# A change to a kernel

A Trainium2 kernel in raw Bass. Each change is traced through the code before it is run; then its result is given, and at the end why.

## The inputs

The reference program's inputs, by name, type and shape:

~~~text
x: float32 [6250, 256]
src: int32 [100000]
dst: int32 [100000]
L0_gnn_W1: float32 [6, 256, 256]
L0_gnn_b1: float32 [6, 256]
L0_gnn_g1: float32 [6, 256]
L0_gnn_be1: float32 [6, 256]
L0_gnn_W2: float32 [6, 256, 256]
L0_gnn_b2: float32 [6, 256]
L0_gnn_g2: float32 [6, 256]
L0_gnn_be2: float32 [6, 256]
L0_mix_kln_weight: float32 [8, 1, 32]
L0_mix_kln_bias: float32 [8, 1, 32]
L0_mix_vln_weight: float32 [8, 1, 32]
L0_mix_vln_bias: float32 [8, 1, 32]
L0_ffn_Wr: float32 [256, 8]
L0_ffn_br: float32 [8]
L0_ffn_W1: float32 [8, 256, 256]
L0_ffn_b1: float32 [8, 256]
L0_ffn_g1: float32 [8, 256]
L0_ffn_be1: float32 [8, 256]
L0_ffn_m1: float32 [8, 256]
L0_ffn_v1: float32 [8, 256]
L0_ffn_W2: float32 [8, 256, 256]
L0_ffn_b2: float32 [8, 256]
L0_ffn_g2: float32 [8, 256]
L0_ffn_be2: float32 [8, 256]
L0_ffn_m2: float32 [8, 256]
L0_ffn_v2: float32 [8, 256]
L0_ffn_Wo: float32 [8, 256, 256]
L0_ffn_bo: float32 [8, 256]
~~~

## The kernel

This version passes the check below. Parts that the changes do not touch are left out, as marked.

~~~python
import concourse.bass as bass
from concourse import mybir
from contextlib import ExitStack
P = 128
LANES = 16
def gps_layer(nc, N, E, x, src, dst, dst_next, base, gnn_w1, gnn_w2, gnn_par, mix_par, ffn_w, ffn_par, ffn_wr, ffn_br,
              ffn_bo, out):
    fp32, i32 = mybir.dt.float32, mybir.dt.int32
    bf16, i16, u8, f32r = mybir.dt.bfloat16, mybir.dt.int16, mybir.dt.uint8, mybir.dt.float32r
    ALU, ACT, AX = mybir.AluOpType, mybir.ActivationFunctionType, mybir.AxisListType
    D = gnn_w1.shape[3]
    FB = D // P
# ... lines 13 to 16 left out
    NT = (N + P - 1) // P
    NP = NT * P
    CT = 7
    NC = NT // CT
# ... lines 21 to 23 left out
    TA, TB = 4, 3
    NA, NB = TA * P, TB * P
    PAD = NP - N
    EJ = 4
    ET = src.shape[1]
    S = NC
# ... lines 30 to 36 stand in the diff
    NG = ET // GJ
    G0, G1 = ST // GJ, GS // GJ
    N1 = S * G1
    GPS = len(QS)
    NGR = S * GPS
    BJ = 2
    BW = 24
    BU = AT // BJ
    NBLD = S * BU
    BR = 3
    HB = [(0, 17), (17, 33), (33, 49)]
    BC = len(HB)
# ... lines 49 to 54 stand in the diff
    REAL = (E + P - 1) // P
    EPS_LN, EPS_BN, EPS_STD, EPS_FFN = 1e-5, 1e-5, 1e-5, 1e-3
    assert NC * CT == NT and S * ST == ET and TA + TB == CT and GS % GJ == 0 and ST % GJ == 0 and AT % BJ == 0
    assert PAD < HN and HN <= 512 and N - (NT - 1) * P > 0 and UW <= 512 and HB[-1][1] == NT
    assert all((b - a) * BW <= 512 for a, b in HB) and W1G > NDG and W1G + 2 * NC - 4 >= (S - 1) * G1 + QS[1] + 2
    assert all((b - a) * GJ <= 12 for a, b in zip(QS, QS[1:] + [G1]))
    y_table = nc.dram_tensor("y_table", (NP, D), fp32).ap()
    adjacency = nc.dram_tensor("adjacency", (S, NC, P, CT * UW), u8).ap()
    xn_cols = nc.dram_tensor("xn_cols", (P, FB, NP), fp32).ap()
    x_t = x.rearrange("(t p) f -> p t f", p=P)
    y_t = y_table.rearrange("(t p) f -> p t f", p=P)
    ds = bass.ds
    ctx = ExitStack()
    with ctx:
        def sb(name, shape, dt=fp32):
            return ctx.enter_context(nc.sbuf_tensor(name, shape, dt))
# ... lines 71 to 80 stand in the diff
        BIG = sb("BIG", [P, BIG_BYTES // 4])
        def at(start, size, dt=fp32):
            assert start + size <= BIG_BYTES
            a = BIG[:, start // 4:(start + size) // 4]
            return a if dt == fp32 else a.bitcast(dt)
        def f32r_at(name, shape, address):
            return nc.alloc_sbuf_tensor_at(name, shape, f32r, offset=address)
# ... lines 88 to 98 stand in the diff
        place = [0]
        def temp(n, dt=fp32, width=4):
            start, place[0] = place[0], place[0] + n * width
            return at(start, n * width, dt)
        dst_i, brow_i, dnx_i = (temp(ET, i32) for _ in range(3))
        dst_f, outside, brow_f, dnx_f, bad = (temp(ET) for _ in range(5))
        shi_i, slo_i = (temp(DT, i32) for _ in range(2))
        shi_f, rp, low_, fits = (temp(DT) for _ in range(4))
        gb_f, gmin_f, sb_f = temp(NG), temp(NG), temp(S)
        off_f, off_bad = temp(NBLD), temp(NBLD)
        xin = [temp(CT * D).rearrange("p (t f) -> p t f", f=D)]
        assert place[0] <= X_BYTES
        place[0] = YC_AT
        wide = temp(BR * BJ * NT * BW, bf16, 2).rearrange("p (i j n) -> p i j n", i=BR, j=BJ)
        assert place[0] <= YC_AT + YC_BYTES
        place[0] = YC_AT + YC_BYTES
        srcoh = temp(BR * BJ * P, bf16, 2).rearrange("p (i j n) -> p i j n", i=BR, j=BJ)
        key, slo = temp(DT), temp(DT)
        assert place[0] <= AC_AT
        place[0] = AC_AT
        xn2 = [temp(CT * D).rearrange("p (t f) -> p t f", f=D) for _ in range(2)]
        assert place[0] <= LD_AT
        place[0] = LD_AT
        xin.append(temp(CT * D).rearrange("p (t f) -> p t f", f=D))
# ... lines 123 to 135 stand in the diff
        h1T = G[:, 0:FB * CN].rearrange("p (b n) -> p b n", b=FB)
        h2T = G[:, FB * CN + X * D:2 * FB * CN + X * D].rearrange("p (b n) -> p b n", b=FB)
        bo_b = G[:, FB * CN:FB * CN + X * D].rearrange("p (e f) -> p e f", e=X)
        xn = G[:, 6144 - CT * D:6144].rearrange("p (t f) -> p t f", f=D)
        mixin = [G[:, i * FB * CN:(i + 1) * FB * CN].rearrange("p (b n) -> p b n", b=FB) for i in range(2)]
        mrow = G[:, 0:4 * D].rearrange("p (k f) -> p k f", k=4)
        mxc = [G[:, (4 + i) * D:(5 + i) * D] for i in range(2)]
        msq, msum, mvec = (G[:, (6 + i) * D:(7 + i) * D] for i in range(3))
        rel = sb("rel", [P, ET])
# ... lines 145 to 147 left out
        sb_i = sb("sb_i", [P, S], i32)
        off_i = sb("off_i", [P, NBLD], i32)
        step_i = sb("step_i", [P, NBLD], i32)
        idx = sb("idx", [P, ET], i32)
# ... lines 152 to 172 left out
        iota = sb("iota", [P, P])
        wstart_i = sb("wstart_i", [P, NT], i32)
        wstart = sb("wstart", [P, NT])
# ... lines 176 to 191 left out
        wmx = sb("wmx", [P, 3, NT])
        wgt = sb("wgt", [P, NT, X])
        bank = [ctx.enter_context(nc.psum_tensor(f"bank{i}", [P, 512], fp32)) for i in range(8)]
        s_const, s_w1, s_w2, s_wf = (sem(f"s_{n}") for n in ("const", "w1", "w2", "wf"))
        s_x = [sem(f"s_xc{c}") for c in range(NC)]
        s_bo, s_xt, s_mp, s_lix, s_out = (sem(f"s_{n}") for n in ("bo", "xt", "mp", "lix", "out"))
        s_xs = [sem(f"s_xs{i}") for i in range(2)]
# ... lines 199 to 204 stand in the diff
        s_stray = [sem(f"s_stray{i}") for i in range(EJ)]
        s_held = sem("s_held")
        s_pool, s_poolv, s_viol, s_prep, s_flag, s_fp, s_fpsq = (
            sem(f"s_{n}") for n in ("pool", "poolv", "viol", "prep", "flag", "fp", "fpsq"))
        s_ln, s_lnsq, s_xn, s_tr, s_zx, s_zero = (sem(f"s_{n}") for n in ("ln", "lnsq", "xn", "tr", "zx", "zero"))
        s_h, s_y, s_rcA, s_rcD = (sem(f"s_{n}") for n in ("h", "y", "rcA", "rcD"))
        s_oh, s_gh, s_gl, s_mmq, s_ev, s_gt, s_add = (sem(f"s_{n}") for n in ("oh", "gh", "gl", "mmq", "ev", "gt", "add"))
        s_sh, s_sl, s_ac, s_dn, s_dad = (sem(f"s_{n}") for n in ("sh", "sl", "ac", "dn", "dad"))
        s_am, s_doh, s_dmm, s_aev = (sem(f"s_{n}") for n in ("am", "doh", "dmm", "aev"))
        s_lr, s_loh, s_lmm, s_lev, s_ltr, s_ladd = (sem(f"s_{n}") for n in ("lr", "loh", "lmm", "lev", "ltr", "ladd"))
        s_mv, s_msq, s_kv, s_kvadd, s_ms, s_msum, s_mf, s_mm = (
            sem(f"s_{n}") for n in ("mv", "msq", "kv", "kvadd", "ms", "msum", "mf", "mm"))
        s_par, s_z1, s_z1e, s_bst, s_bn, s_bnsq, s_bnr, s_a1, s_z2, s_z2e = (
            sem(f"s_{n}") for n in ("par", "z1", "z1e", "bst", "bn", "bnsq", "bnr", "a1", "z2", "z2e"))
        s_h6, s_ftr, s_x2, s_logit, s_lgd, s_wv, s_wexp, s_fh, s_fe, s_fo, s_fb, s_fa = (
            sem(f"s_{n}") for n in ("h6", "ftr", "x2", "logit", "lgd", "wv", "wexp", "fh", "fe", "fo", "fb", "fa"))
        block = ctx.enter_context(nc.Block())
        def hold(eng, s, value):
            eng.wait_ge(s, value)
            eng.sem_inc(s_held, 1)
# ... lines 225 to 233 left out
        SLOT_USES = [(N1 - q + RQ - 1) // RQ for q in range(RQ)]
        LAND_USES = [(NBLK - k + NL - 1) // NL for k in range(NL)]
        def first_layer(l):
            return isinstance(l, int) and l == 0
        def tile_of(n):
            return n // G1 * ST + n % G1 * GJ
        GROUPS = [(u * G1 + a, u * G1 + b - 1) for u in range(S) for a, b in zip(QS, QS[1:] + [G1])]
        GROUP_OF = [g for g, (a, b) in enumerate(GROUPS) for _ in range(a, b + 1)]
        def ends_group(n):
            return GROUP_OF[n] if 0 <= n < N1 and GROUPS[GROUP_OF[n]][1] == n else None
        CHUNKS = [4, 5, 6, 0, 1, 2, 3]
        def row_buffer(pos):
            return CHUNKS[pos % NRB] % NRB
        def stored(l, c):
            return ((l - 1) * len(range(c % NRB, NC, NRB)) + c // NRB + 1) * LANES
        def loaded(l, pos):
            i = row_buffer(pos)
            first = [p for p in range(NC) if row_buffer(p) == i]
            if first_layer(l):
# ... lines 253 to 260 stand in the diff
            if first_layer(l):
                return range(0)
            m = 2 * NBLK - PRE
            return range(PRE + min(n, NDG) * m // NDG, PRE + min(n + 1, NDG) * m // NDG)
        def builds_at(n):
            return range(min(n, N1 - 1) * NBLD // (N1 - 1), min(n + 1, N1 - 1) * NBLD // (N1 - 1))
        def w1_at(l, n):
            x_ = n - W1G
            return x_ if not first_layer(l) and 0 <= x_ < HALVES - 2 else None
        def pair_tiles(m):
            return 2 if m < YP - 1 else CT - 2 * (YP - 1)
        def group_bank(g):
            return bank[4 + g % 2]
        def build_bank(B, c):
            return bank[((0, 1, 6), (2, 3, 7))[B % 2][c]]
        def half_cols(c, h):
            return c * CN + h * HN, c * CN + (h + 1) * HN
        def z1_bank(h, fo):
            return bank[2 * h + fo]
        @block.sync
        def _(sp):
# ... lines 282 to 284 left out
            loads = [(dst_i, dst), (dnx_i, dst_next),
                     (brow_i[:, 0:REAL], dst[0:1, 0:REAL].rearrange("a t -> (a t)").partition_broadcast(P)),
                     (idx[:, :], src),
# ... lines 288 to 292 left out
            assert len(loads) == N_CONST
# ... lines 294 to 297 left out
            def store_rows(l, c):
                hold(sp, s_rcA, (l - 1) * NC + c + 1)
                hold(sp, s_rcD, ((l - 1) * NC + c + 1) * (YP - 1))
                sp.dma_start(y_t[:, c * CT:(c + 1) * CT, :], Rb[c % NRB]).then_inc(s_yd[c % NRB], LANES)
# ... lines 302 to 310 left out
            def load_block(l, k):
# ... lines 312 to 315 left out
                sp.dma_start(Land[k % NL].rearrange("p t w -> p (t w)"), adjacency[k % S, CHUNKS[k // S]]
                             ).then_inc(s_ap[k % NL], LANES)
# ... lines 318 to 322 left out
            def stray_indices(l):
# ... lines 324 to 326 left out
                with sp.If(strays):
                    with sp.Fori(0, LG) as g:
                        sp.wait_ge(s_ladd, 1 + (l * LG + g) * NT)
# ... lines 330 to 344 left out
            sp.wait_ge(s_fl[1], S // 2 * LANES)
# ... lines 346 to 349 left out
            sp.wait_ge(s_fl[0], (S + 1) // 2 * LANES)
            load_block(0, NL - 1)
            sp.wait_ge(s_mmq, N1)
# ... lines 353 to 369 left out
            sp.wait_ge(s_mmq, L * N1)
            sp.wait_ge(s_dn, L * 2 * NBLK)
# ... lines 372 to 388 left out
            t0 = (NC - 1) * CT
            sp.dma_start(out[t0 * P:(NT - 1) * P, :].rearrange("(t p) f -> p t f", p=P),
                         Xrow[:, t0:NT - 1, :]).then_inc(s_out, LANES)
            sp.dma_start(out[(NT - 1) * P:N, :], Xrow[0:P - PAD, NT - 1, :]).then_inc(s_out, LANES)
            sp.wait_ge(s_out, (NC + 1) * LANES)
        @block.gpsimd
        def _(pool):
# ... lines 396 to 400 left out
            nc.gpsimd.iota(iota_i[:, :], [[1, P]], base=0, channel_multiplier=0).then_inc(s_pool, 1)
            nc.gpsimd.iota(wstart_i[:, :], [[P, NT]], base=0, channel_multiplier=0).then_inc(s_pool, 1)
            nc.gpsimd.iota(gmin_i[:, :], [[CN, S], [0, G0]], base=0, channel_multiplier=0).then_inc(s_pool, 1)
            nc.gpsimd.iota(iota16, [[1, NT * BW]], base=0, channel_multiplier=0).then_inc(s_pool, 1)
# ... lines 405 to 414 left out
                pool.wait_ge(s_pool, 11 + side)
            def mix_sums():
                for r in range(NT):
                    hold(pool, s_mv, (r + 1) * N_MV)
                    if r > 0:
# ... lines 420 to 436 stand in the diff
                strays = pool.value_load(flag[0:1, 0:1], min_val=0, max_val=ET * P)
                with pool.If(strays):
                    with pool.Fori(0, LG) as g:
                        pool.wait_ge(s_ladd, 1 + (l * LG + g) * NT)
# ... lines 441 to 447 stand in the diff
                if first_layer(l):
                    for i in range(2):
                        hold(pool, s_xs[i], (NC + 1 - i) // 2 * LANES)
                    hold(pool, s_const, N_CONST * LANES)
                else:
                    for c in range(NC - NRB, NC):
                        hold(pool, s_yd[c % NRB], stored(l, c))
                general_pass(l)
                for n in range(N1):
# ... lines 457 to 463 left out
        def _(pe):
            mm, tr = nc.tensor.matmul, nc.tensor.transpose
            def transposes(q, rows, free):
                for k in range(CT):
# ... lines 468 to 473 left out
                    for b in range(FB):
                        last = tr(bank[(4 if k < TA else 6) + b][:, i * P:(i + 1) * P],
                                  rows[:, k, b * P:(b + 1) * P], ident[:, :])
                    if k in (TA - 1, CT - 1):
                        last.then_inc(s_tr, 1)
            def rows_of_h(l):
                for c in range(NC):
                    pe.wait_ge(s_h, (l - 1) * NC + c + 1)
                    for m in range(YP):
                        if c > 0 and m == 0:
                            pe.wait_ge(s_rcA, (l - 1) * NC + c)
                        elif c > 0:
                            pe.wait_ge(s_rcD, ((l - 1) * NC + c - 1) * (YP - 1) + m)
                        for i in range(pair_tiles(m)):
                            t = c * CT + 2 * m + i
                            for b in range(FB):
                                last = tr(bank[m][:, i * D + b * P:i * D + (b + 1) * P],
                                          Zt[:, b, t * P:(t + 1) * P], ident[:, :])
                        last.then_inc(s_y, 1)
            def quad(l, n):
                g, q = GROUP_OF[n], n % 2
                first, last_ = (n == e for e in GROUPS[g])
# ... lines 496 to 513 stand in the diff
                for b in range(FB):
                    last = tr(group_bank(g)[:, b * P:(b + 1) * P], grow[:, g % 2, b * P:(b + 1) * P], ident[:, :])
                last.then_inc(s_gt, 1)
            def general_pass(l):
                strays = pe.value_load(flag[0:1, 0:1], min_val=0, max_val=ET * P)
                with pe.If(strays):
                    with pe.Fori(0, LG) as g:
                        for j in range(EJ):
                            hold(pe, s_stray[j], (l * LG + g + 1) * LANES)
                        with pe.Fori(0, NT) as w:
# ... lines 524 to 530 stand in the diff
                            for b in range(FB):
                                last = tr(bank[7][:, b * P:(b + 1) * P], grow[:, 0, b * P:(b + 1) * P], ident[:, :])
                            last.then_inc(s_ltr, 1)
                    hold(pe, s_ladd, 1 + (l + 1) * LG * NT)
            def build_adjacency(B):
                u, q, i = B // BU, B % BU, B % BR
                d = pe.value_load(step_i[0:1, B:B + 1], min_val=0, max_val=BW - 1) if q else None
                for c, (h0, h1) in enumerate(HB):
# ... lines 539 to 541 left out
                    for j in range(BJ):
                        if c == 0:
                            pe.wait_ge(s_doh, B * 2 * BJ + 2 * (j + 1))
                        last = mm(dest, srcoh[:, i, j, :], wide[:, i, j, h0 * BW:h1 * BW],
                                  start=(j == 0), stop=(j == BJ - 1))
                        if q and j == 0:
                            k = (B - 1) % BR
                            mm(dest.rearrange("p (h w) -> p h w", w=BW)[:, :, 0], srcoh[:, k, BJ - 1, :],
# ... lines 550 to 552 left out
            def mix_products(r):
# ... lines 554 to 556 left out
                for b in range(FB):
                    last = mm(bank[7][:, D + b * P:D + (b + 1) * P], mxc[r % 2][:, b * P:(b + 1) * P],
                              mxc[r % 2][:, b * P:(b + 1) * P], start=True, stop=True)
                last.then_inc(s_kv, 1)
            def mix_totals():
                pe.wait_ge(s_msum, NT)
                pe.wait_ge(s_kvadd, NT)
                pe.wait_ge(s_mp, LANES)
                mm(bank[7][:, 0:D], ones[:, :], msum, start=True, stop=True)
                for b in range(FB):
                    f = slice(b * P, (b + 1) * P)
                    mm(bank[7][:, D + b:D + b + 1], msum[:, f], ones[:, 0:1], start=True, stop=True)
                    for k in range(2):
                        last = mm(bank[7][:, D + (k + 1) * FB + b:D + (k + 1) * FB + b + 1], mrow[:, k, f],
                                  ident[:, 0:1], start=True, stop=True)
                last.then_inc(s_mf, 1)
            def dense_half(l, x_):
                k, h = x_ // 2, x_ % 2
                pos = k // S
                if h == 0:
                    if k % S == 0:
                        pe.wait_ge(s_sl, l * NC + pos + 1)
                    if k >= 2:
                        pe.wait_ge(s_dad, (l * NBLK + k - 1) * FB)
                pe.wait_ge(s_ac, l * 2 * NBLK + x_ + 1)
                for i in range(CA) if h == 0 else range(CA, CT):
# ... lines 583 to 589 stand in the diff
                n0, n1 = half_cols(c, h)
                if h == 0:
                    pe.wait_ge(s_add, l * NGR + ((c + 1) * GPS + 1 if c < NC - 1 else NGR))
                if x_ == 0:
                    pe.wait_ge(s_dad, (l + 1) * NBLK * FB)
                    hold(pe, s_w1, (l + 1) * LANES)
                if x_ >= 2:
                    pe.wait_ge(s_z1e, l * HALVES + x_ - 1)
                for fo in range(FB):
                    for b in range(FB):
                        last = mm(z1_bank(h, fo)[:, 0:HN], W1[:, b, fo * P:(fo + 1) * P], Zt[:, b, n0:n1],
                                  start=(b == 0), stop=(b == FB - 1))
                    last.then_inc(s_z1, 1)
            def gather_stage(l):
# ... lines 604 to 606 left out
                for n in range(N1):
                    quad(l, n)
                    if first_layer(l):
# ... lines 610 to 618 left out
                if first_layer(l):
                    for k in range(NBLK):
# ... lines 621 to 624 left out
                    mix_products(NBLK - 1)
                    mix_totals()
                for x_ in range(0 if first_layer(l) else HALVES - 2, HALVES):
                    w1_half(l, x_)
            def w2_stage(l):
                hold(pe, s_w2, (l + 1) * LANES)
# ... lines 631 to 651 left out
            mm(bank[7][:, 0:2], ones[:, :], n_bad[:, :], start=True, stop=True).then_inc(s_viol, 1)
            pe.wait_ge(s_prep, N_PREP)
            mm(bank[7][:, 0:1], ones[:, :], n_out[:, :], start=True, stop=True).then_inc(s_prep, 1)
# ... lines 655 to 730 left out
        def _(act):
# ... lines 732 to 736 left out
            def evict_transposed(q, c, free):
                for a, (n, off, b0) in enumerate(((NA, 0, 4), (NB, NA, 6))):
                    act.wait_ge(s_tr, q * 2 + a + 1)
                    free(a)
                    for b in range(FB):
                        last = nc.scalar.copy(Zt[:, b, c * CN + off:c * CN + off + n], bank[b0 + b][:, 0:n])
# ... lines 743 to 749 left out
            def rows_of_h(l):
                affine(0, ACT.Relu, s_h)
                for c in range(NC):
                    if c >= NRB:
                        act.wait_ge(s_yd[c % NRB], stored(l, c - NRB))
                    act.wait_ge(s_y, ((l - 1) * NC + c) * YP + 1)
                    nc.scalar.copy(Rb[c % NRB][:, 0:2, :], bank[0][:, 0:2 * D].rearrange("p (t f) -> p t f", f=D)
# ... lines 757 to 759 left out
            def high_terms(l, pos):
                if pos >= 2:
                    act.wait_ge(s_dn, l * 2 * NBLK + (pos - 1) * 2 * S)
                if first_layer(l) or pos >= NRB:
                    act.wait_ge(s_rl[row_buffer(pos)], loaded(l, pos))
                else:
                    act.wait_ge(s_rcA, (l - 1) * NC + CHUNKS[pos] + 1)
# ... lines 767 to 784 stand in the diff
                act.wait_ge(s_z1, (l * HALVES + x_ + 1) * FB)
                for fo in range(FB):
                    last = nc.scalar.copy(Zt[:, fo, n0:n1], z1_bank(h, fo)[:, 0:HN])
                last.then_inc(s_z1e, 1)
            def bn_sqrt(n):
                act.wait_ge(s_bn, n * N_BN + FB + 1)
                af(bsd[:, :], bve[:, :], ACT.Sqrt).then_inc(s_bnsq, 1)
            def w2_stage(l):
                def evict(c):
                    for h in range(2):
                        n0, n1 = half_cols(c, h)
                        act.wait_ge(s_z2, (l * HALVES + 2 * c + h + 1) * FB)
                        for fo in range(FB):
                            last = nc.scalar.copy(Zt[:, fo, n0:n1], bank[2 * h + fo][:, 0:HN])
# ... lines 799 to 811 left out
            def clear_block(u):
                if u >= 2:
                    act.wait_ge(s_fl[u % 2], u // 2 * LANES)
                nc.scalar.copy(Aclear[u % 2], zero[:, 0:1].broadcast_to([P, NT * UW // 4])).then_inc(s_am, 1)
            def move_adjacency(B):
                u, q = B // BU, B % BU
                off = act.value_load(off_i[0:1, B:B + 1], min_val=0, max_val=UW - BW)
                if q == 0:
                    act.wait_ge(s_am, u + 1)
                for c, (h0, h1) in enumerate(HB):
# ... lines 822 to 824 left out
                    nc.scalar.copy(Abuf[u % 2][:, h0:h1, ds(off, BW)], build_bank(B, c)[:, 0:(h1 - h0) * BW].rearrange(
                        "p (h w) -> p h w", w=BW)).then_inc(s_aev, 1)
            def store_block(u):
                act.wait_ge(s_aev, (u + 1) * BU * BC)
                act.dma_start(adjacency[u].rearrange("c p w -> p c w"),
                              Abuf[u % 2].rearrange("p (c t) w -> p c (t w)", c=NC)).then_inc(s_fl[u % 2], LANES)
# ... lines 831 to 894 left out
            with act.Fori(0, NC) as c:
                for e in range(X):
                    for second, buf in enumerate((h1T, h2T)):
                        for h in range(2):
                            for fo in range(FB):
                                act.wait_ge(s_fh, (c * X + e) * 8 + 4 * second + 2 * h + fo + 1)
                                af(buf[:, fo, h * HN:(h + 1) * HN], bank[2 * h + fo][:, 0:HN], ACT.Relu,
# ... lines 902 to 904 left out
        def _(dve):
            V = nc.vector
            tt, tsc, stt = V.tensor_tensor, V.tensor_scalar, V.scalar_tensor_tensor
            dve.sem_inc(s_ladd, 1)
            dve.sem_inc(s_fa, 2)
            def steps(s, start, total):
                n = [0]
                def step(ins):
                    n[0] += 1
                    assert n[0] <= total
                    ins.then_inc(s, 1)
                    hold(dve, s, start + n[0])
                return step
            def layer_norm(q, rows, dest, free):
                for k in range(CT):
                    V.bn_stats(lst[:, k, :], rows(k)).then_inc(s_ln, 1)
                for k in range(CT):
                    hold(dve, s_ln, q * N_LN + k + 1)
                    V.bn_aggr(lmv[:, k, :], lst[:, k, :]).then_inc(s_ln, 1)
                dve.wait_ge(s_ln, q * N_LN + 2 * CT)
                tsc(lve[:, :], lmv[:, :, 1], EPS_LN, None, ALU.add).then_inc(s_ln, 1)
# ... lines 926 to 929 left out
                for k in range(CT):
                    tsc(dest[:, k, :], rows(k), lmv[:, k, 0:1], lrs[:, k:k + 1], ALU.subtract,
                        ALU.mult).then_inc(s_xn, 1)
            def copy_rows(l, c):
                if c >= NRB:
                    dve.wait_ge(s_yd[c % NRB], stored(l, c - NRB))
                for m in range(1, YP):
                    n = pair_tiles(m)
                    dve.wait_ge(s_y, ((l - 1) * NC + c) * YP + m + 1)
                    V.tensor_copy(Rb[c % NRB][:, 2 * m:2 * m + n, :], bank[m][:, 0:n * D].rearrange(
                        "p (t f) -> p t f", f=D)).then_inc(s_rcD, 1)
            def low_terms(l, pos):
                dve.wait_ge(s_sh, l * NC + pos + 1)
                tt(Ych[pos % 2][:, :, 1, :], Rb[row_buffer(pos)], Ych[pos % 2][:, :, 0, :].bitcast(fp32),
# ... lines 944 to 958 stand in the diff
                    dve.wait_ge(s_dmm, (B - BR + 2) * BC)
                for j in range(BJ):
                    t = B * BJ + j
                    tsc(srcoh[:, i, j, :], iota16[:, 0:P], slo[:, t:t + 1], None, ALU.is_equal).then_inc(s_doh, 1)
                    tsc(wide[:, i, j, :], iota16[:, :], key[:, t:t + 1], None, ALU.is_equal).then_inc(s_doh, 1)
            def mix_tile(r):
                step = steps(s_mv, r * N_MV, N_MV)
                hv = lambda a: a.rearrange("p (h c) -> p h c", c=HC)
                hb = lambda a: a.unsqueeze(2).broadcast_to([P, HEADS, HC])
# ... lines 968 to 971 left out
                step(tsc(mh[:, 0, :], mh[:, 0, :], 1.0 / HC, None, ALU.mult))
# ... lines 973 to 975 left out
                step(tt(hv(x_), hv(xm), hb(mh[:, 0, :]), ALU.subtract))
                step(tt(msq, x_, x_, ALU.mult))
                step(V.tensor_reduce(mh[:, 1, :], hv(msq), AX.X, ALU.add))
                dve.wait_ge(s_msq, r + 1)
                step(tsc(mh[:, 3, :], mh[:, 2, :], EPS_STD, None, ALU.add))
                step(V.reciprocal(mh[:, 0, :], mh[:, 3, :]))
                step(tt(hv(x_), hv(x_), hb(mh[:, 0, :]), ALU.mult))
            def mix_matrix():
# ... lines 984 to 987 left out
                step(V.tensor_copy(mcol[:, :, :], bank[7][:, D:D + 3 * FB].rearrange("p (k b) -> p k b", b=FB)))
                step(tt(mvec, wv, bank[7][:, 0:D], ALU.mult))
                step(stt(mvec, bv, float(N), mvec, ALU.mult, ALU.add))
                for b in range(FB):
                    m, f = kvacc[:, b, :], slice(b * P, (b + 1) * P)
                    step(tt(m, m, wv[:, f], ALU.mult))
                    step(stt(m, bv[:, f], mcol[:, 0, b:b + 1], m, ALU.mult, ALU.add))
                    step(tsc(m, m, mcol[:, 1, b:b + 1], None, ALU.mult))
                    step(stt(m, mvec[:, f], mcol[:, 2, b:b + 1], m, ALU.mult, ALU.add))
                    step(tt(m, m, headmask[:, :], ALU.mult))
                for b in range(FB):
                    last = tt(kvacc[:, b, :], kvacc[:, b, :], ident[:, :], ALU.add)
                last.then_inc(s_mm, 1)
            def add_mix_products(r):
# ... lines 1002 to 1004 left out
                tt(kvacc[:, :, :], kvacc[:, :, :],
                   bank[7][:, D:2 * D].rearrange("p (b w) -> p b w", b=FB), ALU.add).then_inc(s_kvadd, 1)
            def group_rows(l, g):
                dve.wait_ge(s_mmq, l * N1 + GROUPS[g][1] + 1)
                if g >= 2:
                    dve.wait_ge(s_gt, l * NGR + g - 1)
                if first_layer(l):
                    V.tensor_copy(grow[:, g % 2, :], group_bank(g)[:, 0:D]).then_inc(s_ev, 1)
# ... lines 1013 to 1015 left out
            def add_group(l, g, dense):
# ... lines 1017 to 1021 left out
                if not first_layer(l):
                    dve.wait_ge(s_dad, l * NBLK * FB + dense)
# ... lines 1024 to 1026 left out
            def add_dense(l, k, groups):
                u = k % S
                first = dve.value_load(sb_i[0:1, u:u + 1], min_val=0, max_val=N - 1)
                dve.wait_ge(s_dn, l * 2 * NBLK + 2 * k + 2)
                if groups or not first_layer(l):
                    dve.wait_ge(s_add, l * NGR + groups)
                for b in range(FB):
                    if not (first_layer(l) and k == 0 and b == 0):
                        dve.wait_ge(s_dad, (l * NBLK + k) * FB + b)
                    win = Zt[:, b, ds(first, UW)]
                    tt(win, win, bank[2 * (k % 2) + b][:, 0:UW], ALU.add).then_inc(s_dad, 1)
# ... lines 1038 to 1044 left out
            def general_pass(l):
                strays = dve.value_load(flag[0:1, 0:1], min_val=0, max_val=ET * P)
                with dve.If(strays):
                    with dve.Fori(0, LG) as g:
                        with dve.Fori(0, NT) as w:
                            n = (l * LG + g) * NT + w
# ... lines 1051 to 1053 left out
                            V.tensor_tensor(onehotL, iota[:, :].unsqueeze(1).broadcast_to([P, EJ, P]),
                                            relL[:, :].unsqueeze(2).broadcast_to([P, EJ, P]),
                                            ALU.is_equal).then_inc(s_loh, 1)
                            dve.wait_ge(s_lmm, n + 1)
                            V.tensor_copy(grow[:, 0, :], bank[7][:, 0:D]).then_inc(s_lev, 1)
# ... lines 1059 to 1061 left out
                            tt(win, win, bank[7][:, 0:D].rearrange("p (b w) -> p b w", b=FB),
                               ALU.add).then_inc(s_ladd, 1)
                            dve.wait_ge(s_ladd, 1 + n + 1)
            def gather_stage(l):
                dense = [0]
                def after_half(x_, groups):
                    if x_ % 2:
                        add_dense(l, x_ // 2, groups)
                        dense[0] += FB
                        if x_ // 2 % S == 2 and x_ // 2 // S + 1 < NC:
                            low_terms(l, x_ // 2 // S + 1)
                if not first_layer(l):
                    low_terms(l, 0)
                general_pass(l)
# ... lines 1076 to 1087 stand in the diff
                        group_rows(l, ends_group(n - 1))
                    for x_ in halves_at(l, n - 1) if n > 0 else ():
                        after_half(x_, added)
                    if ends_group(n - 2) is not None:
                        add_group(l, ends_group(n - 2), dense[0])
# ... lines 1093 to 1098 left out
                if first_layer(l):
                    V.memset(msum, 0.0).then_inc(s_ms, 1)
                    low_terms(l, 0)
                    for k in range(NBLK):
# ... lines 1103 to 1106 left out
                    add_mix_products(NBLK - 1)
                    mix_matrix()
                for x_ in range(0 if first_layer(l) else HALVES - 2, HALVES):
                    z1_stats(l, x_)
            def bn_coefficients(n, o):
                hold(dve, s_bst, (n + 1) * FB * HALVES)
# ... lines 1113 to 1115 left out
                step(tsc(bve[:, :], bmv[:, :, 1], EPS_BN, None, ALU.add))
                step(tt(bmu[:, :], bmv[:, :, 0], parl[:, o, :], ALU.add))
                step(tt(bmu[:, :], parl[:, o, :], bmu[:, :], ALU.subtract))
                dve.wait_ge(s_bnsq, n + 1)
                step(V.reciprocal(brs[:, :], bsd[:, :]))
                step(tt(bsc[:, :], brs[:, :], parl[:, o + 1, :], ALU.mult))
                step(tt(bsh[:, :], bmu[:, :], bsc[:, :], ALU.mult))
                tt(bsh[:, :], bsh[:, :], parl[:, o + 2, :], ALU.add).then_inc(s_bnr, 1)
# ... lines 1124 to 1136 left out
            V.tensor_copy(iota[:, :], iota_i[:, :]).then_inc(s_poolv, 1)
# ... lines 1138 to 1214 left out
            V.tensor_copy(flag[:, :], bank[7][:, 0:1]).then_inc(s_flag, 1)
            for i in range(2):
                tsc(fsc[:, i, :, :], fpar[:, 5 * i + 4, :, :], EPS_FFN, None, ALU.add).then_inc(s_fp, 1)
# ... lines 1218 to 1224 left out
            for i in range(2):
                tt(fsh[:, i, :, :], fsh[:, i, :, :], fpar[:, 5 * i + 2, :, :], ALU.add).then_inc(s_fp, 1)
# ... lines 1227 to 1243 left out
            def rows_x2(c):
                dve.wait_ge(s_x[c], 2 * LANES)
                for k in range(CT):
                    T = c * CT + k
                    dve.wait_ge(s_ftr, T + 1)
                    tt(Xrow[:, T, :], Xrow[:, T, :], bank[T % 4][:, 0:D], ALU.add).then_inc(s_x2, 1)
# ... lines 1250 to 1255 left out
            def take_logits(c):
                dve.wait_ge(s_logit, c + 1)
                tt(wgt[:, c * CT:(c + 1) * CT, :], bank[7][:, NB:NB + CT * X].rearrange("p (t e) -> p t e", e=X),
                   br[:, :].unsqueeze(1).broadcast_to([P, CT, X]), ALU.add).then_inc(s_lgd, 1)
# ... lines 1260 to 1279 left out
            with dve.Fori(0, NC) as c:
                row = lambda k: Xrow[:, ds(c * CT + k, 1), :].rearrange("p t f -> p (t f)")
                for e in range(X):
# ... lines 1283 to 1287 left out
                    for k in range(CT):
                        dve.wait_ge(s_fb, S_ * CT + k + 1)
                        dve.wait_ge(s_fo, S_ * CT + k + 1)
                        stt(row(k), bank[4 + k % 4][:, 0:D], w(k), row(k), ALU.mult, ALU.add).then_inc(s_fa, 1)
def kernel(**inputs):
# ... lines 1293 to 1296 left out
    N, D = a["x"].shape
# ... lines 1298 to 1301 left out
    NP = -(-N // P) * P
    TILES = 16
    ET = -(-E // (P * TILES)) * TILES
# ... lines 1305 to 1343 left out
~~~

## The check

Each version is built for the chip and then run in the instruction-level simulator with its race detector on. The run must end, and the outputs must be finite and agree with the reference within bounds. A version can fail by a data race, a semaphore race, a deadlock, NaN or inf, wrong values, a read of memory that it has not written, or a refusal by the build. The simulator fills memory that was never written with NaN and refuses most reads of bytes that still belong to an earlier tile. The race detector takes semaphore waits and drains, with what follows from them, as order. Queue order serves between TensorE's matmuls and transposes, except in the row-tile case below; on another engine it does not order a compute instruction's write after an earlier compute instruction's read, whatever the distance. It also counts as data races, when nothing orders them, two engines on one PSUM bank and 32-partition quadrant, reads included; two matmuls from different row tiles of one tiling mode into one bank and quadrant; and two Pool instructions in which different Q7 cores both read or both write the same 16 partitions, the cores being counted from each operand's start partition. A wait on an engine's compute instruction covers its earlier compute instructions. Most reads of SBUF or PSUM bytes last written under another tensor's name are refused, padding included.

## Change 1, to the kernel above

~~~diff
--- before.py
+++ after.py
@@ -30,7 +30,7 @@
     ST = ET // S
     GJ = 4
     QS = [0, 3, 6, 9, 11]
-    RQ = 4
+    RQ, RQ0 = 4, 4
     AT = 60
     GS = ST - AT
     UW = 512
@@ -49,6 +49,7 @@
     DT = S * AT
     NBLK = NC * S
     CA = 4
+    NAC = 3
     NL = 3
     PRE, NDG, W1G = 6, 74, 75
     LG = ET // EJ
@@ -71,10 +72,10 @@
         def sem(name):
             return ctx.enter_context(nc.semaphore(name))
         X_BYTES, W_BYTES = NT * D * 4, 3 * X * FB * D * 4
-        YC_BYTES, AC_BYTES, LD_BYTES = CT * 2 * D * 4, CT * UW * 4, CT * UW
+        YC_BYTES, AC_BYTES, LD_BYTES = CT * 2 * D * 4, CA * UW * 4, CT * UW
         YC_AT = X_BYTES
         AC_AT = YC_AT + 2 * YC_BYTES
-        LD_AT = AC_AT + AC_BYTES
+        LD_AT = AC_AT + (NAC - 1) * AC_BYTES
         BIG_BYTES = LD_AT + NL * LD_BYTES
         assert BIG_BYTES >= X_BYTES + W_BYTES and 2 * NT * UW <= X_BYTES
         BIG_AT = (nc.sbuf_base + 31) // 32 * 32
@@ -88,11 +89,13 @@
         Xrow = at(0, X_BYTES).rearrange("p (t f) -> p t f", f=D)
         We = at(X_BYTES, W_BYTES).rearrange("p (k e b f) -> p k e b f", k=3, e=X, b=FB)
         Ych = [f32r_at(f"Ych{i}", [P, CT, 2, D], BIG_AT + YC_AT + i * YC_BYTES) for i in range(2)]
-        Ac = f32r_at("Ac", [P, CT, UW], BIG_AT + AC_AT)
+        QUAD_BYTES = GJ * 2 * D * 4
+        Ac = [f32r_at(f"Ac{i}", [P, CA, UW], BIG_AT + a)
+              for i, a in enumerate((AC_AT, AC_AT + AC_BYTES, 2 * QUAD_BYTES))]
         Land = [at(LD_AT + k * LD_BYTES, LD_BYTES, u8).rearrange("p (t w) -> p t w", w=UW) for k in range(NL)]
-        RAW_BYTES, RB_BYTES, NRB = RQ * GJ * D * 4, CT * D * 4, 3
+        RB_BYTES, NRB = CT * D * 4, 3
         RB_AT = X_BYTES - NRB * RB_BYTES
-        assert RAW_BYTES <= RB_AT and NT * UW <= RB_AT
+        assert 2 * QUAD_BYTES + AC_BYTES <= RB_AT and NT * UW <= RB_AT and len(Ac) == NAC
         Rb = [at(RB_AT + i * RB_BYTES, RB_BYTES).rearrange("p (t f) -> p t f", f=D) for i in range(NRB)]
         Aclear = [at(i * NT * UW, NT * UW) for i in range(2)]
         Abuf = [at(i * NT * UW, NT * UW, u8).rearrange("p (h w) -> p h w", w=UW) for i in range(2)]
@@ -123,13 +126,14 @@
         iota16 = temp(NT * BW, i16, 2)
         Z = sb("Z", [P, FB * (NP + UW)])
         Zt = Z[:, :].rearrange("p (b n) -> p b n", b=FB)
-        GS_BYTES = 2 * GJ * 2 * D * 4
+        GS_BYTES = 2 * QUAD_BYTES
         G_AT = (nc.sbuf_base + 31) // 32 * 32
         G = sb("G", [P, (GS_BYTES + 2 * D * 4 + 3 * GJ * P * 4) // 4])
-        Gsp = f32r_at("Gsp", [P, 2, GJ, 2, D], G_AT)
-        raw0, raw1 = (a.rearrange("p (q j f) -> p q j f", j=GJ, f=D) for a in (
-            G[:, 0:RAW_BYTES // 4], at(0, RAW_BYTES)))
-        assert RAW_BYTES <= GS_BYTES
+        places = [G[:, 0:GS_BYTES // 4], at(0, GS_BYTES)]
+        Gsp = [f32r_at(f"Gsp{q}", [P, GJ, 2, D], (G_AT, BIG_AT)[q // 2] + q % 2 * QUAD_BYTES) for q in range(RQ)]
+        raw = [places[q // 2].rearrange("p (q j k f) -> p q j k f", q=2, j=GJ, k=2)[:, q % 2, :, 1, :] for q in range(RQ)]
+        raw0 = [G[:, q * GJ * D:(q + 1) * GJ * D].rearrange("p (j f) -> p j f", j=GJ) for q in range(RQ0)]
+        assert RQ0 * GJ * D * 4 <= GS_BYTES and RQ == 4
         grow = G[:, GS_BYTES // 4:GS_BYTES // 4 + 2 * D].rearrange("p (i f) -> p i f", i=2)
         onehot = f32r_at("onehot", [P, 2, GJ, P], G_AT + GS_BYTES + 2 * D * 4)
         onehotL = G[:, GS_BYTES // 4 + 2 * D + 2 * GJ * P:].rearrange("p (j n) -> p j n", j=GJ)
@@ -199,6 +203,7 @@
         s_mixin = [sem(f"s_mixin{i}") for i in range(2)]
         s_yd = [sem(f"s_yd{i}") for i in range(NRB)]
         s_rl = [sem(f"s_rl{i}") for i in range(NRB)]
+        s_g0 = [sem(f"s_g0{q}") for q in range(RQ0)]
         s_g = [sem(f"s_g{q}") for q in range(RQ)]
         s_fl = [sem(f"s_fl{i}") for i in range(2)]
         s_ap = [sem(f"s_ap{k}") for k in range(NL)]
@@ -253,8 +258,11 @@
                 return (first.index(pos) + 1) * LANES
             later = [p for p in first if p >= NRB]
             return (len(first) + (l - 1) * len(later) + later.index(pos) + 1) * LANES
-        def raw(l):
-            return raw0 if first_layer(l) else raw1
+        def gathered(l, n):
+            if first_layer(l):
+                return raw0[n % RQ0], s_g0[n % RQ0], (n // RQ0 + 1) * GJ * LANES
+            q = n % RQ
+            return raw[q], s_g[q], ((l - 1) * SLOT_USES[q] + n // RQ + 1) * GJ * LANES
         def halves_before(l):
             return range(0, 0 if first_layer(l) else PRE)
         def halves_at(l, n):
@@ -420,17 +428,15 @@
                         hold(pool, s_msum, r)
                     nc.gpsimd.tensor_tensor(msum, msum, mxc[r % 2], ALU.add).then_inc(s_msum, 1)
             def gather(l, n):
-                q = n % RQ
-                if n >= RQ:
-                    if first_layer(l):
-                        hold(pool, s_mmq, n - RQ + 1)
-                    else:
-                        hold(pool, s_gl, (l - 1) * N1 + n - RQ + 1)
+                rows, s_rows, _ = gathered(l, n)
+                turn = RQ0 if first_layer(l) else RQ
+                if n >= turn:
+                    hold(pool, s_mmq, l * N1 + n - turn + 1)
                 for j in range(GJ):
                     t = tile_of(n) + j
                     nc.gpsimd.indirect_dma_start(
-                        out=raw(l)[:, q, j, :], out_offset=None, in_=y_table,
-                        in_offset=bass.IndirectOffsetOnAxis(ap=idx[:, t:t + 1], axis=0)).then_inc(s_g[q], LANES)
+                        out=rows[:, j, :], out_offset=None, in_=y_table,
+                        in_offset=bass.IndirectOffsetOnAxis(ap=idx[:, t:t + 1], axis=0)).then_inc(s_rows, LANES)
             def general_pass(l):
                 if first_layer(l):
                     pool.wait_ge(s_flag, 1)
@@ -441,7 +447,7 @@
                         hold(pool, s_lix, (l * LG + g + 1) * LANES)
                         for j in range(EJ):
                             nc.gpsimd.indirect_dma_start(
-                                out=raw(l)[:, 0, j, :], out_offset=None, in_=y_table,
+                                out=gathered(l, 0)[0][:, j, :], out_offset=None, in_=y_table,
                                 in_offset=bass.IndirectOffsetOnAxis(ap=idxL[:, j:j + 1], axis=0)).then_inc(s_stray[j], LANES)
                     hold(pool, s_ladd, 1 + (l + 1) * LG * NT)
             def gather_stage(l):
@@ -496,18 +502,19 @@
                 pe.wait_ge(s_oh, l * N1 + n + 1)
                 if first and g >= 2:
                     pe.wait_ge(s_add, l * NGR + g - 1)
+                rows, s_rows, there = gathered(l, n)
                 if first_layer(l):
-                    pe.wait_ge(s_g[n % RQ], (n // RQ + 1) * GJ * LANES)
+                    pe.wait_ge(s_rows, there)
                 else:
                     pe.wait_ge(s_gl, (l - 1) * N1 + n + 1)
                 for j in range(GJ):
                     start, stop = first and j == 0, last_ and j == GJ - 1
                     if first_layer(l):
-                        last = mm(group_bank(g)[:, 0:D], onehot[:, q, j, :].bitcast(fp32), raw(l)[:, n % RQ, j, :],
+                        last = mm(group_bank(g)[:, 0:D], onehot[:, q, j, :].bitcast(fp32), rows[:, j, :],
                                   start=start, stop=stop)
                     else:
                         last = mm(group_bank(g)[:, 0:2 * D], onehot[:, q, j, :],
-                                  Gsp[:, q, j, :, :].rearrange("p k f -> p (k f)"), start=start, stop=stop)
+                                  Gsp[n % RQ][:, j, :, :].rearrange("p k f -> p (k f)"), start=start, stop=stop)
                 last.then_inc(s_mmq, 1)
             def group_columns(l, g):
                 pe.wait_ge(s_ev, l * NGR + g + 1)
@@ -524,7 +531,7 @@
                             n = (l * LG + g) * NT + w
                             pe.wait_ge(s_loh, n + 1)
                             for j in range(EJ):
-                                last = mm(bank[7][:, 0:D], onehotL[:, j, :], raw(l)[:, 0, j, :],
+                                last = mm(bank[7][:, 0:D], onehotL[:, j, :], gathered(l, 0)[0][:, j, :],
                                           start=(j == 0), stop=(j == EJ - 1))
                             last.then_inc(s_lmm, 1)
                             pe.wait_ge(s_lev, n + 1)
@@ -583,7 +590,7 @@
                     for s in range(2):
                         for b in range(FB):
                             last = mm(bank[2 * (k % 2) + b][:, 0:UW], Ych[pos % 2][:, i, s, b * P:(b + 1) * P],
-                                      Ac[:, i, :], start=(i == 0 and s == 0), stop=(i == CT - 1 and s == 1))
+                                      Ac[x_ % NAC][:, i - CA * h, :], start=(i == 0 and s == 0), stop=(i == CT - 1 and s == 1))
                 last.then_inc(s_dn, 1)
             def w1_half(l, x_):
                 c, h = x_ // 2, x_ % 2
@@ -767,18 +774,21 @@
                     act.wait_ge(s_rcD, ((l - 1) * NC + CHUNKS[pos] + 1) * (YP - 1))
                 nc.scalar.copy(Ych[pos % 2][:, :, 0, :], Rb[row_buffer(pos)]).then_inc(s_sh, 1)
             def quad_high(l, n):
-                act.wait_ge(s_g[n % RQ], (l * SLOT_USES[n % RQ] + n // RQ + 1) * GJ * LANES)
-                if n >= 2:
-                    act.wait_ge(s_mmq, l * N1 + n - 1)
-                nc.scalar.copy(Gsp[:, n % 2, :, 0, :], raw(l)[:, n % RQ, :, :]).then_inc(s_gh, 1)
+                rows, s_rows, there = gathered(l, n)
+                act.wait_ge(s_rows, there)
+                if n >= RQ:
+                    act.wait_ge(s_mmq, l * N1 + n - RQ + 1)
+                nc.scalar.copy(Gsp[n % RQ][:, :, 0, :], rows).then_inc(s_gh, 1)
             def cast_half(l, x_):
                 k, h = x_ // 2, x_ % 2
                 if h == 0:
                     act.wait_ge(s_ap[k % NL], (l * LAND_USES[k % NL] + k // NL + 1) * LANES)
-                if k > 0:
-                    act.wait_ge(s_dn, l * 2 * NBLK + x_ - 1)
+                if x_ >= NAC:
+                    act.wait_ge(s_dn, l * 2 * NBLK + x_ - NAC + 1)
+                if first_layer(l) and x_ == NAC - 1:
+                    act.wait_ge(s_fl[(S - 1) % 2], (S - 1) // 2 * LANES + LANES)
                 t0, t1 = (0, CA) if h == 0 else (CA, CT)
-                nc.scalar.copy(Ac[:, t0:t1, :], Land[k % NL][:, t0:t1, :]).then_inc(s_ac, 1)
+                nc.scalar.copy(Ac[x_ % NAC][:, 0:t1 - t0, :], Land[k % NL][:, t0:t1, :]).then_inc(s_ac, 1)
             def evict_z1(l, x_):
                 c, h = x_ // 2, x_ % 2
                 n0, n1 = half_cols(c, h)
@@ -944,15 +954,15 @@
                    ALU.subtract).then_inc(s_sl, 1)
             def quad_low(l, n):
                 dve.wait_ge(s_gh, (l - 1) * N1 + n + 1)
-                tt(Gsp[:, n % 2, :, 1, :], raw(l)[:, n % RQ, :, :], Gsp[:, n % 2, :, 0, :].bitcast(fp32),
+                tt(Gsp[n % RQ][:, :, 1, :], gathered(l, n)[0], Gsp[n % RQ][:, :, 0, :].bitcast(fp32),
                    ALU.subtract).then_inc(s_gl, 1)
             def one_hots(l, n):
                 t = tile_of(n)
                 if n >= 2:
                     dve.wait_ge(s_mmq, l * N1 + n - 1)
-                V.tensor_tensor(onehot[:, n % 2, :, :], iota[:, :].unsqueeze(1).broadcast_to([P, GJ, P]),
-                                rel[:, t:t + GJ].unsqueeze(2).broadcast_to([P, GJ, P]),
-                                ALU.is_equal).then_inc(s_oh, 1)
+                for j in range(GJ):
+                    last = tsc(onehot[:, n % 2, j, :], iota[:, :], rel[:, t + j:t + j + 1], None, ALU.is_equal)
+                last.then_inc(s_oh, 1)
             def build_one_hots(B):
                 i = B % BR
                 if B >= BR:
@@ -1076,12 +1086,14 @@
                 for x_ in halves_before(l):
                     after_half(x_, 0)
                 added = 0
+                if not first_layer(l):
+                    quad_low(l, 0)
                 for n in range(N1):
                     if first_layer(l):
                         for B in builds_at(n):
                             build_one_hots(B)
-                    else:
-                        quad_low(l, n)
+                    elif n + 1 < N1:
+                        quad_low(l, n + 1)
                     if n + 1 < N1:
                         one_hots(l, n + 1)
                     if ends_group(n - 1) is not None:
~~~

### Trace

1. Hunks in order.
- `RQ, RQ0 = 4, 4` splits ring depths; `NAC = 3` is new.
- `AC_BYTES` falls from CT to CA tiles; two Ac buffers sit at `AC_AT`, so `LD_AT` moves.
- `Ac` becomes three f32r tensors, the third inside BIG at `2 * QUAD_BYTES`; `RAW_BYTES` goes.
- `Gsp` becomes four slots (two in G, two in BIG); `raw[q]` is the k=1 half of slot q; `raw0` has four slots in G.
- `s_g0` is new; `gathered(l, n)` returns rows, semaphore and count.
- `gather` waits on `s_mmq` instead of `s_gl`; stray gathers and matmuls use `gathered(l, 0)[0]`.
- `quad`, `dense_half`, `quad_high`, `cast_half`, `quad_low` are reindexed.
- `one_hots` becomes GJ `tsc` instructions; DVE runs `quad_low` one quad ahead.

2. Sizes. The shapes of G (6144 words) and FB give D=256 with CT=7, NT=49, S=NC=7. QUAD_BYTES=4·2·256·4=8192, AC_BYTES=4·512·4=8192, X_BYTES=50176, RB_AT=50176−21504=28672. The new assertion needs 16384+8192=24576 <= 28672, and NT·UW=25088 also fits. `xn2` takes 14336 of the 16384 bytes at AC_AT. `xin[1]` and `iota16` end at 7168+2352=9520 of Land's 10752. BIG grows by 2048 bytes; G is unchanged. The whole SBUF total cannot be formed from the printed lines, and the growth is small.

3. Does the third Ac buffer hit live bytes? It is BIG 16384..24576. `Abuf[0]` is 0..25088, `Abuf[1]` starts at 25088, Rb at 28672, and the BIG gather slots end at 16384. So the only conflict in layer 0 is with stores of even u, the last being u=6. First use is x_=2 = NAC−1, which has `act.wait_ge(s_fl[(S - 1) % 2], (S - 1) // 2 * LANES + LANES)`: s_fl[0] >= 3·16+16=64. Stores u=0,2,4,6 give exactly 64, so all have landed. Writes to Abuf are ACT's own copies, and store_block waits `s_aev` before each store. This closes. At the end, Xrow loads follow `sp.wait_ge(s_dn, L * 2 * NBLK)`, so PE has finished with Ac.

4. Ac rotation. Cast x writes Ac[x%3], last read by dense half x−3. `act.wait_ge(s_dn, l*2*NBLK + x_ - NAC + 1)`: x=3 waits 1, x=50 waits 48, x=97 waits 95, and each equals the count after half x−3. For x=0,1,2 of a later layer, ACT has already waited on `s_z1`, and PE issues those products after every dense half. Indices: even halves write tiles 0..3, odd halves 3 tiles in 0..2; PE reads `i - CA * h`, 0..3 or 0..2. Closed. `s_ac` still rises once per half, so `l*2*NBLK + x_ + 1` matches.

5. Can raw and Gsp share bytes? `places[q//2]` viewed as (q j k f) is 2·4·2·256=4096 words, and [:, q%2, :, 1, :] is [P,4,256], the k=1 halves of `Gsp[q]` at (G_AT, BIG_AT)[q//2] + q%2·8192. The gather writes it under G or BIG; ACT and DVE read it under that name; DVE overwrites it as Gsp; PE reads Gsp. Names match at each read. `quad_low` reads and writes exactly the same addresses element for element. The Trainium skill says tensor_tensor has no 2x_2P mode, so the split-half overlap hazard does not arise. DVE overwrites only after `s_gh`, which follows ACT's read of raw.

6. Slot reuse. gather(l,n) with n>=4 holds `s_mmq >= l*N1+n-3`, so quad n−4 is complete: n=4 waits 1, n=90 waits 87 (N1=91 if G1=13). That quad waited `s_gl`, so DVE's write is also covered. `quad_high` waits the same count before writing the high half. The old `s_gl` wait would be too early for shared bytes, but it has been replaced. Closed.

7. First gathers of a layer have no mmq wait and now write G, which layer 0 used for `mrow`, `mxc`, `msum`. Pool holds `s_yd` for chunks 4,5,6. Those stores follow rows_of_h, which follows layer 0's batch norm and products, issued by PE after `mix_totals` and by DVE after `mix_matrix`. Hence every mix read precedes the stores. For later layers the same chain covers the previous quads.

8. Counts. `s_g0` reaches (n//4+1)·64 in layer 0. `s_g` starts at layer 1, with (l−1)·SLOT_USES[q] + n//4 + 1 uses of 64; nothing adds to it in layer 0. A slot's next four DMAs start only after its quad is complete, so a wait never mixes two uses. Strays use `s_stray`, and pool holds `s_ladd` before gather 0. The symbolic l of later layers enters only arithmetic.

9. `one_hots`: four `tsc` instructions fill onehot[:, n%2, j]; `last.then_inc(s_oh, 1)` covers the earlier three. The scalar `rel[:, t+j:t+j+1]` is [P,1] fp32 beside fp32 iota, and the output shape is [P,128]. Legal on VectorE. The WAR wait `s_mmq >= l*N1+n-1` precedes all four.

10. Does running quad_low early deadlock? At DVE iteration n, quad_low(n+1) needs ACT's quad_high(n+1), which needs gather n+1, hence quads through n−3; their one-hots and low parts came in earlier iterations. ACT's calling loop is left out. Take the harsher arrangement, casts and z1 evictions of step n before quad_high(n+1). Casts for halves_at(n), about 1.24 per step, need dense x−3, at latest in step n−1; that needs the add of x−6, at latest around step n−3, which DVE serves one iteration later. Before DVE's iteration n, this is done.

11. z1 part. w1_half(0) at n=75 needs all dense adds; halves end at step 73 and are added at DVE iteration 74, before quad_low(76) in iteration 75. For c=5, n=85 it needs 5·6+1=31 groups; group 30 ends at 80 and is added at iteration 82. quad(n) itself needs quad_low(n), issued in iteration n−1, and a first quad of group g needs g−2 added, at or before iteration n−1. No cycle appears in these waits.

12. PSUM: banks are unchanged; dense, group and z1 waits stay as printed. In `dense_half` the start and stop flags are untouched.

13. Weighing: no race, stale name or wrong count was found. The riskiest new access is the gather DMA into the k=1 half of a Gsp slot, closed by `hold(pool, s_mmq, l * N1 + n - turn + 1)`; next is Ac[2] over Abuf[0], closed by the `s_fl` wait. Residual risk lies in the left-out ACT loop and the unformed SBUF total. Forecast: it passes.

Verdict before the run: it passes the check (chance of passing: 86 in 100).

### Result

The version passed the check.

## Why change 1 passed

A near version failed with a data race:

~~~text
RaceCondition: Single-core race (core 0)
WRITE(Ac2_53) without proper synchronization with prior op READ(BIG) that updates s_fl0 to 64, but this WRITE only waited on s_fl0 >= 48. The prior op is SDMA packets on HWDGE queue of Activation (qActDynamicHW) engines 0,1,2,3,4,5,6,7,8,9,10,11,12,13,14,15 (#13 on engine 0).
Prior Instruction I-25197 : ACT DMACopy wait:S[s_aev]>=630 out=[dt.uint8@adjacency_set+19267584:[[3584, 128], [458752, 7], [1, 3584]]] in=[dt.uint8@BIG_set:[[105984, 128], [3584, 7], [1, 3584]]] queue=qActDynamicHW mode=Copy oob_is_err=True cce_op=AluOpType.bypass single_packet=False ant_dge_precooked=True  update:S[s_fl0]+=16
[cut]
~~~

From that version to this one:

~~~diff
--- before.py
+++ after.py
@@ -786,4 +786,6 @@
                 if x_ >= NAC:
                     act.wait_ge(s_dn, l * 2 * NBLK + x_ - NAC + 1)
+                if first_layer(l) and x_ == NAC - 1:
+                    act.wait_ge(s_fl[(S - 1) % 2], (S - 1) // 2 * LANES + LANES)
                 t0, t1 = (0, CA) if h == 0 else (CA, CT)
                 nc.scalar.copy(Ac[x_ % NAC][:, 0:t1 - t0, :], Land[k % NL][:, t0:t1, :]).then_inc(s_ac, 1)
~~~

The easiest place to break was the third Ac buffer. `Ac[2]` lies in BIG at `2 * QUAD_BYTES`, bytes 16384 to 24576, inside `Abuf[0]` (0 to 25088). `store_block(6)` reads `Abuf[0]` by DMA, and issuing that DMA from ACT's own queue does not order ACT's later writes after its read.

The line that keeps it right is `act.wait_ge(s_fl[(S - 1) % 2], (S - 1) // 2 * LANES + LANES)`, which is s_fl[0] >= 64: four even stores of 16.

The near version lacks exactly these lines. Its message names the write to Ac2, the prior read of BIG that brings s_fl0 to 64, and a known wait of only 48. The offset 19267584 is 6·7·458752, so the store is u=6, and s_aev >= 630 fits 7·30·3. The 48 agrees with `clear_block(6)`.

Half 2 belongs to block 1. The call that loads it is in left-out lines, but the message credits the write with only s_fl0 >= 48, so `s_ap` brings no such order. Before the change Ac lay at `AC_AT`, outside Abuf, so nothing was needed.

The rule comes from the message; the Trainium skill agrees that a DMA's data is settled only at its full semaphore count.

On a chip. No chip run of this version is shown, and a pass in the simulator leaves that open.

The trace in hindsight. The forecast was right. Step 3 decided it: it placed `Ac[2]` over `Abuf[0]`, named store u=6 and recounted the wait as 64; the near version's message confirms that pair. Steps 5 and 6 close the other main risk, the gather into half of a Gsp slot: quad n−4 is complete, for instance 87 at n=90.



Step 10 rested on the left-out ACT loop, and step 2 could not form the full SBUF total. N1=91 in step 6 assumes G1=13. The pass settles the deadlock doubt and the space doubt for this build and simulator.

To carry over. When a change places a new buffer over bytes that an earlier phase stores by DMA, find every store that reads them and check that the first compute write there is ordered after each one's full semaphore count, by its own wait or by what follows from other waits, even when the same engine issued the DMA.
